# A change to a kernel

A Trainium2 kernel in Tile for eight cores. Each change is traced through the code before it is run; then its result is given, and at the end why.

## The inputs

From the reference program:

~~~python
kernel_name = 'mk_cond_resid_d1_seqx_r4_ac04f9'
~~~

The reference program's inputs, by name, type and shape, before any split over the cores:

~~~text
x: bfloat16 [32, 64, 1024]
cond_512: bfloat16 [32, 128]
L0_cond_weights: bfloat16 [4, 64, 64, 3]
L0_cond_biases: bfloat16 [4, 64]
L0_cond_mod_w: bfloat16 [4, 64, 128]
L0_cond_mod_b: bfloat16 [4, 64]
~~~

## The kernel

This version passes the check below.

~~~python
from contextlib import ExitStack
import concourse.bass as bass
from concourse import mybir
from concourse.libnrt import (
    PhysicalAddress,
    get_dma_mask_from_physical,
    logical_to_physical_core_id,
)
F32 = mybir.dt.float32
BF16 = mybir.dt.bfloat16
ACT = mybir.ActivationFunctionType
OP = mybir.AluOpType
E = mybir.EngineType
L = 1024
PAD = 3
EPS = 1e-8 * 64 * 9
CK = [1.0, 6.0, 15.0, 20.0, 15.0, 6.0, 1.0]
CHUNKS = [(256, 256), (512, 256), (768, 256), (0, 256)]
PIECES = [(252, 516), (516, 772), (772, 1024), (0, 252)]
STORES = [(0, 2, 2, 2), (0, 6, 2, 2), (0, 3, 2, 7), (0, 5, 4, 2), (0, 12, 4, 1)]
STORES += [(1, 2, 4, 1), (1, 6, 6, 1), (1, 12, 4, 1)]
STORES += [(2, 2, 4, 1), (2, 6, 6, 1), (2, 12, 4, 1), (3, 2, 4, 1), (3, 6, 6, 1), (3, 12, 4, 1)]
US = lambda s: range(s[1], s[1] + s[2] * s[3], s[3])
def input_shard_spec():
    ax = ("core_a", "core_b", "hbm")
    return {"x": (ax, None, None), "cond_512": (ax, None)}
def kernel(tc, ins, outs):
    nc = tc.nc
    x, style = ins["x"], ins["cond_512"]
    w, bias = ins["L0_cond_weights"], ins["L0_cond_biases"]
    mw, mb = ins["L0_cond_mod_w"], ins["L0_cond_mod_b"]
    out = outs[0]
    pe, dve, act, pool = nc.tensor, nc.vector, nc.scalar, nc.gpsimd
    H = (slice(0, 64), slice(64, 128))
    with tc.sbuf_pool(name="sb", bufs=1) as sb, tc.psum_pool(name="ps", bufs=1) as ps:
        n_bank, sent = [0], [0]
        def bank(shape, tag):
            n_bank[0] += 1
            return ps.tile(shape, F32, name=f"bk{n_bank[0]}", tag=tag, bufs=1)
        T = lambda shape, dt, name: sb.tile(shape, dt, name=name)
        zero = T([128, 128], BF16, "zero")
        STY = T([128, 128], BF16, "STY")
        MB = T([128, 64], BF16, "MB")
        BI = T([64, 64], BF16, "BI")
        warm = T([128, 1], F32, "warm")
        eps = T([128, 1], F32, "eps")
        mw_sb = T([128, 2, 128], BF16, "mw_sb")
        w_sb = T([128, 4, 192], BF16, "w_sb")
        X = T([128, 2, L], BF16, "X")
        ident = T([128, 128], BF16, "ident")
        I2 = T([128, 64], BF16, "I2")
        CI = T([128, 7, 64], BF16, "CI")
        Y = T([128, 2, L + 2 * PAD], BF16, "Y")
        Ye = T([128, 2, 16], BF16, "Ye")
        Z = T([128, 2, 20], F32, "Z")
        Y2 = T([128, 2, 16], BF16, "Y2")
        Y3 = T([128, 2, 16], F32, "Y3")
        Rcv = [T([128, 7, 2, wd], BF16, f"rcv{j}") for j, (_, wd) in enumerate(CHUNKS)]
        O = [T([128, 2, wd], BF16, f"O{j}") for j, (_, wd) in enumerate(CHUNKS)]
        styT = T([128, 2, 2, 2], BF16, "styT")
        sty8 = styT[:].rearrange("p h a t -> p (h a t)")
        mwT = T([128, 4, 64], BF16, "mwT")
        WT = T([128, 4, 3, 64], BF16, "WT")
        SQ = T([64, 4, 3, 64], BF16, "SQ")
        s2q = T([64, 4, 8], BF16, "s2q")
        s16 = T([128, 4, 4], F32, "s16")
        s_all = T([64, 4, 8], F32, "s_all")
        sq = T([128, 4, 8], F32, "sq")
        dp = T([128, 4, 8], F32, "dp")
        DPOS = {2: 0, 0: 1, 1: 2, 3: 3}
        d16 = lambda l: dp[:, DPOS[l]]
        mbT = T([128, 4], F32, "mbT")
        W1s = T([128, 2, 3, 64], BF16, "W1s")
        WS = T([128, 3, 64], BF16, "WS")
        WS1 = T([128, 3, 64], BF16, "WS1")
        B0 = T([128, 2, 3, 64], BF16, "B0")
        V = T([128, 2, 5, 64], BF16, "V")
        W2c = T([128, 9, 64], BF16, "W2c")
        G = T([128, 2, 7, 64], BF16, "G")
        e23 = T([128, 2], F32, "e23")
        dd = T([128, 2], F32, "dd")
        db = T([128, 2], F32, "db")
        eb0 = T([128, 2, 2], F32, "eb0")
        es = T([128, 2, 2], F32, "es")
        eb = T([128, 2, 2], F32, "eb")
        sv = T([64, 8], BF16, "sv")
        v3 = T([128, 2], F32, "v3")
        v3b = T([128, 2], BF16, "v3b")
        W3f = T([128, 64], F32, "W3f")
        W3s = T([128, 64], BF16, "W3s")
        seen = T([128, 1], F32, "seen")
        XB = T([128, 2, L], F32, "XB")
        XE = T([128, 2, 2, 2], F32, "XE")
        XBe = T([128, 2, 2, 5], BF16, "XBe")
        wv = w[:, :, :, :].rearrange("l o c k -> o l (c k)")
        xv = x[:, :, :].rearrange("(t h) c l -> t (h c) l", h=2)
        wk = lambda rows, l, k: w_sb[rows, l - rows.start // 64].rearrange("p (c k) -> p k c", k=3)[:, k]
        with ExitStack() as stack:
            stack.enter_context(tc.manual_schedule(engines={E.PE, E.DVE, E.Activation, E.Pool, E.SP}))
            S = bank([128, 512], "S")
            E1 = bank([128, 512], "E1")
            pdvw = S[:, 0:256].rearrange("p (l n) -> p l n", l=4)
            pdv = pdvw[:, :, 0:8]
            p_b = S[:, 256:258]
            psvw = E1[:, 0:256].rearrange("p (l n) -> p l n", l=4)
            psv = psvw[:, :, 0:8]
            p_st = E1[:, 256:264].rearrange("p (a h t) -> p a h t", a=2, h=2)
            ec = [b[:, 272:284] for b in (S, E1)]
            ez = [b[:, 300:340].rearrange("p (t s n) -> p t s n", t=2, s=2) for b in (S, E1)]
            e3 = [b[:, 340:364].rearrange("p (t s n) -> p t s n", t=2, s=2) for b in (S, E1)]
            e4 = [b[:, 364:368].rearrange("p (s n) -> p s n", s=2) for b in (S, E1)]
            def smm(dst, lhsT, rhs, start=False, stop=True):
                pe.matmul(dst, lhsT, rhs, start=start, stop=stop, skip_group_check=True)
            def mm2(dst, lhsT, rhs, **kw):
                for c in range(2):
                    pe.matmul(dst[H[c]], lhsT, rhs, **kw)
            def fill(dst, *cols):
                for n in cols:
                    pe.matmul(dst[:, 0:n], zero[:], zero[:, 0:1].to_broadcast([128, n]), start=True, stop=True)
            def fill4(p0, p1, n, rows=(0, 1)):
                for r in rows:
                    for c in range(2):
                        pe.matmul(
                            (p0, p1)[r][H[c], 0:n], zero[H[r], 0:64], zero[H[r], 0:1].to_broadcast([64, n]),
                            start=True, stop=True,
                        )
            dve.memset(STY[:], 0.0)
            dve.memset(zero[:], 0.0)
            dve.memset(MB[:], 0.0)
            dve.memset(eps[:], EPS)
            dve.memset(BI[:], 0.0)
            nc.sync.dma_start(
                out=mw_sb[:], in_=mw[:, :, :].rearrange("l c s -> (l c) s").rearrange("(p a) s -> p a s", a=2)
            )
            nc.scalar.dma_start(out=w_sb[0:64, 2:3], in_=wv[:, 2:3])
            nc.gpsimd.dma_start(out=STY[0:4], in_=style[:, :])
            nc.gpsimd.dma_start(out=MB[0:4], in_=mb[:, :])
            w01 = wv[:, 0:2]
            w01 = bass.AP(w01.tensor, w01.offset, [[64 * 192, 2]] + [list(d) for d in w01.ap])
            nc.sync.dma_start(out=w_sb[:, 0:2], in_=w01)
            nc.sync.dma_start(out=w_sb[0:64, 3:4], in_=wv[:, 3:4])
            nc.sync.dma_start(out=BI[0:4], in_=bias[:, :])
            nc.sync.dma_start(out=X[:, 0], in_=xv[0])
            nc.sync.dma_start(out=X[:, 1], in_=xv[1])
            act.activation(warm[:], zero[:, 0:1], ACT.Sqrt)
            pool.memset(ident[:], 0.0)
            pool.affine_select(
                out=ident[:], in_=ident[:], compare_op=OP.not_equal, fill=1.0,
                base=0, pattern=[[-1, 128]], channel_multiplier=1,
            )
            cc = stack.enter_context(
                tc.collective(
                    replica_groups=[list(range(8))], shared_outs=[r[:] for r in Rcv], sems=len(STORES) + 1
                )
            )
            for ap in (Ye[:], Z[:], Y2[:], Y3[:], Y[:, :, 0:PAD], Y[:, :, L + PAD :]):
                pool.memset(ap, 0.0)
            dve.tensor_tensor(I2[:], ident[:, 0:64], ident[:, 64:128], op=OP.add)
            FB = bank([128, 512], "E0")
            fill(FB, *[256] * 8, 128)
            p_mw = [bank([128, 128], t) for t in ("b0", "b4")]
            for a in range(2):
                pe.matmul(p_mw[a][:], mw_sb[:, a], ident[:], start=True, stop=True)
            fill(FB, 192)
            pe.matmul(p_st[:, 0], STY[:], ident[:, 0:4], start=True, stop=True)
            pe.matmul(p_st[:, 1], STY[:], ident[:, 0:4].rearrange("p (t h) -> p h t", t=2), start=True, stop=True)
            fill(FB, 192)
            mwv = mwT[:].rearrange("p l c -> p (l c)").rearrange("p (q a) -> p a q", a=2)
            act.copy(mwv[:, 1], p_mw[1][:])
            dve.tensor_copy(mwv[:, 0], p_mw[0][:])
            dve.tensor_copy(styT[:].rearrange("p h a t -> p a h t"), p_st)
            for k in range(7):
                dve.tensor_scalar(CI[:, k], I2[:], CK[k] / 32.0, None, op0=OP.mult)
            p_w2, p_w3m = bank([128, 3, 64], "b1"), bank([128, 256], "b2")
            p_w3 = p_w3m[:, 0:192].rearrange("p (k o) -> p k o", k=3)
            p_w01 = bank([128, 2, 3, 64], "b3")
            p_wt = {0: p_w01[:, 0], 1: p_w01[:, 1], 2: p_w2[:], 3: p_w3}
            FB2 = bank([128, 512], "b0")
            p_mb = E1[:, 268:272]
            def w_transpose(l):
                for k in range(3):
                    mm2(p_wt[l][:, k], wk(H[0], l, k), ident[0:64, 0:64], start=True, stop=True)
                    fill4(None, FB2, 64, (1,))
            w_transpose(2)
            def copies(ap, n):
                return bass.AP(ap.tensor, ap.offset, [list(ap.ap[0]), [0, n], list(ap.ap[1])])
            for i, l in enumerate((2, 3, 1, 0)):
                smm(psvw[H[0], l].rearrange("p (b n) -> p b n", n=8), mwT[:, l], copies(sty8, 8), start=(i == 0), stop=False)
                smm(
                    psvw[H[1], l].rearrange("p (b n) -> p b n", n=4), mwT[:, l], copies(sty8[:, 4:8], 16),
                    start=(i == 0), stop=False,
                )
            for c in range(2):
                smm(psv[H[c]], MB[:], ident[:, 0:4].unsqueeze(2).to_broadcast([128, 4, 8]))
            w_transpose(3)
            w_transpose(0)
            act.activation(SQ[:, 2], p_wt[2][0:64], ACT.Square)
            act.activation(s2q[:], psv[0:64], ACT.Square)
            dve.tensor_copy(WT[:, 2], p_wt[2])
            dve.tensor_copy(s16[:], psv[:, :, 0:4])
            dve.tensor_copy(WT[:, 3], p_wt[3])
            dve.tensor_copy(s_all[:], psv[0:64])
            pool.tensor_tensor(
                WS1[:], WT[:, 3], s16[:, 3, 1:2].unsqueeze(2).to_broadcast([128, 3, 64]), op=OP.mult
            )
            pool.tensor_tensor(SQ[:, 3], WT[0:64, 3], WT[0:64, 3], op=OP.mult)
            def demod(l):
                i = DPOS[l]
                for k in range(3):
                    for c, rhs, n in ((0, s2q[:, l], 8), (1, s2q[:, l, 4:8], 4)):
                        smm(
                            pdvw[H[c], i].rearrange("p (b n) -> p b n", n=n), SQ[:, l, k], copies(rhs, 64 // n),
                            start=(l == 2 and k == 0), stop=(k == 2),
                        )
            def root(i0, i1):
                act.activation(sq[:, i0:i1], pdv[:, i0:i1], ACT.Sqrt, bias=eps[:])
            def recip(i0, i1):
                dve.reciprocal(dp[:, i0:i1], sq[:, i0:i1])
            demod(2)
            w_transpose(1)
            root(0, 1)
            act.activation(SQ[:, 0:2], p_w01[0:64], ACT.Square)
            dve.tensor_scalar(WS[:], WT[:, 3], s16[:, 3, 0:1], None, op0=OP.mult)
            dve.reciprocal(dp[:, 0, 0:2], sq[:, 0, 0:2])
            dve.tensor_tensor(e23[:], s16[:, 2, 2:4], s16[:, 1, 2:4], op=OP.mult)
            dve.tensor_scalar(B0[:, 0], WS[:], d16(2)[:, 0:1], None, op0=OP.mult)
            dve.tensor_scalar(B0[:, 1], WS1[:], d16(2)[:, 1:2], None, op0=OP.mult)
            for t in range(2):
                act.activation(W1s[:, t], p_wt[0], ACT.Copy, scale=s16[:, 0, 2 + t : 3 + t])
            pA = bank([128, 5, 64], "b4")
            pB = bank([128, 4, 64], "E0")
            for i, t in enumerate((2, 0, 1)):
                for up in (0, 1):
                    par = (up + t) % 2
                    Ks = list(range(par, 7, 2))
                    pos = (Ks[0] - t + 2 - up) // 2
                    for c in range(2):
                        pe.matmul(
                            (pA, pB)[up][H[c], pos : pos + len(Ks)], wk(H[up], 1, t), CI[H[up], par:7:2],
                            start=(i == 0), stop=(i == 2), skip_group_check=True,
                        )
            def edge_scales(i, l):
                pool.tensor_scalar(eb0[:, i], s16[:, l + 1, 0:2], (0.25, 0.125)[i], None, op0=OP.mult)
                pool.tensor_tensor(
                    es[:, i], eb0[:, i], s16[:, 1, 0:2] if i == 0 else d16(2)[:, 0:2], op=OP.mult
                )
                pool.tensor_scalar(eb[:, i], eb0[:, i], mbT[:, l : l + 1], None, op0=OP.mult)
            def xb(j, t, eng):
                a, b = CHUNKS[j][0], sum(CHUNKS[j])
                if eng is act:
                    act.activation(XB[:, t, a:b], X[:, t, a:b], ACT.Identity, bias=mbT[:, 3:4])
                else:
                    eng.tensor_scalar(XB[:, t, a:b], X[:, t, a:b], mbT[:, 3:4], None, op0=OP.add)
            for c in range(2):
                smm(p_mb[H[c]], BI[:], ident[0:64, 0:4])
            demod(0)
            demod(1)
            root(1, 3)
            dve.tensor_copy(mbT[:], p_mb)
            dve.tensor_copy(W2c[:, 0:5], pA[:])
            act.copy(W2c[:, 5:9], pB[:])
            dve.reciprocal(dp[:, 1:3, 0:2], sq[:, 1:3, 0:2])
            pool.tensor_tensor(W3f[:], WT[:, 3, 0], WT[:, 3, 1], op=OP.add)
            pool.tensor_tensor(W3s[:], W3f[:], WT[:, 3, 2], op=OP.add)
            pool.tensor_scalar(sv[:], s_all[:, 2], mbT[0:64, 1:2], None, op0=OP.mult)
            pool.tensor_tensor(dd[:], d16(0)[:, 0:2], d16(1)[:, 0:2], op=OP.mult)
            pool.tensor_scalar(db[:], d16(1)[:, 0:2], mbT[:, 0:1], None, op0=OP.mult)
            xe_src = X[:].rearrange("p t (a b) -> p t a b", b=2)[:, :, 0:512:511]
            pool.tensor_scalar(XE[:], xe_src, mbT[:, 3:4], None, op0=OP.add)
            pV = [bank([128, 5, 64], t) for t in ("b0", "b2")]
            for t3 in range(3):
                for r in range(2):
                    for c in range(2):
                        pe.matmul(
                            pV[r][H[c], t3 : t3 + 3], wk(H[r], 2, t3), B0[H[r], c],
                            start=(t3 == 0), stop=(t3 == 2), skip_group_check=True,
                        )
            def conv1_taps(j, p, qs):
                c0, c1 = PIECES[j]
                for q in qs:
                    lo, hi = max(c0, -q), min(c1, L - q)
                    for r in range(2):
                        for c in range(2):
                            pe.matmul(
                                p[r][H[c], lo - c0 : hi - c0], W1s[H[r], c, q + 1], X[H[r], c, lo + q : hi + q],
                                start=(q == 0), stop=(q == 1), skip_group_check=True,
                            )
            def conv1(j, tags, qs=(0, -1, 1)):
                p = [bank([128, 512], t) for t in tags]
                conv1_taps(j, p, qs)
                return p
            pc = [bank([128, 512], t) for t in ("b1", "b3")]
            fill4(*pc, 128)
            conv1_taps(0, pc, (0, -1, 1))
            for k in range(3):
                for c in range(2):
                    smm(p_b[H[c]], WT[0:64, 2, k], sv[:, 4 * c : 4 * c + 2], stop=(k == 2))
            demod(3)
            fill4(pc[0][:, 272:], pc[1][:, 272:], 240)
            def v_evac(s0):
                dve.tensor_scalar(V[:, 0, s0:5:2], pV[0][:, s0:5:2], e23[:, 0:1], None, op0=OP.mult)
                act.activation(V[:, 1, s0:5:2], pV[1][:, s0:5:2], ACT.Copy, scale=e23[:, 1:2])
            v_evac(0)
            v_evac(1)
            dve.scalar_tensor_tensor(v3[:], p_b, 2.0, d16(2)[:, 0:2], op0=OP.mult, op1=OP.mult)
            pool.tensor_scalar(v3[:], v3[:], mbT[:, 2:3], None, op0=OP.add)
            pool.tensor_tensor(v3b[:], v3[:], s16[:, 3, 0:2], op=OP.mult)
            xb(0, 0, pool)
            edge_scales(0, 1)
            def conv1_out(j, p, both=False):
                c0, c1 = PIECES[j]
                src = [p[r][:, 0 : c1 - c0] for r in range(2)]
                dst = [Y[:, r, PAD + c0 : PAD + c1] for r in range(2)]
                if not both:
                    dve.tensor_scalar(dst[0], src[0], dd[:, 0:1], db[:, 0:1], op0=OP.mult, op1=OP.add)
                for r in range(0 if both else 1, 2):
                    act.activation(dst[r], src[r], ACT.Identity, scale=dd[:, r : r + 1], bias=db[:, r : r + 1])
            pG = [bank([128, 7, 64], t) for t in ("b4", "E0")]
            us = [-2, 0, 2, 4, 6, -1, 1, 3, 5]
            for i, u in enumerate(us):
                s0 = u % 2
                ns = 3 if s0 == 0 else 2
                q0 = (s0 + u - 4) // 2 + 3
                for r in range(2):
                    for c in range(2):
                        pe.matmul(
                            pG[r][H[c], q0 : q0 + ns], W2c[H[r], i], V[H[r], c, s0:5:2],
                            start=(i == 0), stop=(i == 8), skip_group_check=True,
                        )
            conv1_out(0, pc)
            root(3, 4)
            pc1 = conv1(1, ("b0", "b2"))
            fill4(pc1[0][:, 272:], pc1[1][:, 272:], 160)
            for qs in (slice(2, 4), slice(0, 2), slice(4, 6), slice(6, 7)):
                dve.tensor_copy(G[:, 0, qs], pG[0][:, qs])
                act.copy(G[:, 1, qs], pG[1][:, qs])
            dve.reciprocal(dp[:, 3, 2:4], sq[:, 3, 2:4])
            conv1_out(1, pc1)
            xb(0, 1, act)
            xb(1, 0, pool)
            dve.tensor_copy(seen[:], XB[:, 0, CHUNKS[0][0] : CHUNKS[0][0] + 1])
            def main(j, tags):
                c0, wd = CHUNKS[j]
                p = [bank([128, wd], t) for t in tags]
                for r in range(2):
                    for c in range(2):
                        pe.matmul(
                            p[r][H[c]], W3s[H[r]], v3b[H[r], c : c + 1].to_broadcast([64, wd]), start=True, stop=False
                        )
                for i, q in enumerate((3, 2, 0, 1, 4, 5, 6)):
                    for r in range(2):
                        for c in range(2):
                            pe.matmul(
                                p[r][H[c]], G[H[r], c, q], Y[H[r], c, c0 + q : c0 + q + wd],
                                start=False, stop=(i == 6),
                            )
                return p
            def finish(j, p, ts=(0, 1)):
                c0, wd = CHUNKS[j]
                lo, hi = (2 if c0 == 0 else 0), (wd - 2 if c0 + wd == L else wd)
                for r in ts:
                    dve.scalar_tensor_tensor(
                        O[j][:, r, lo:hi], p[r][:, lo:hi], d16(3)[:, 2 + r : 3 + r], XB[:, r, c0 + lo : c0 + hi],
                        op0=OP.mult, op1=OP.add,
                    )
            def rcv_part(s):
                j, u, n, step = s
                return Rcv[j][:].rearrange("p r t c -> p (r t) c")[:, u - 2 : u - 2 + step * (n - 1) + 1 : step]
            def send(j, t0=0, t1=2, last=False):
                sem = lambda r: next(cc.sems[i] for i, s in enumerate(STORES) if s[0] == j and 2 * r + t0 in US(s))
                sent[0] += 1
                for arm in tc.SwitchCoreId([E.Pool], n=256):
                    rank = arm.logical % 8
                    node = arm.node_id_4
                    phys = [logical_to_physical_core_id(arm.logical - rank + i, node) for i in range(8)]
                    if rank:
                        mask = get_dma_mask_from_physical(phys[rank], phys[0])
                        pa = PhysicalAddress.from_phys(phys[0], node_id=node)
                        cc.remote_dma(
                            Rcv[j][:, rank - 1, t0:t1], O[j][:, t0:t1], remote_sem=sem(rank),
                            pid=pa.pnc, routing_id=pa.rid,
                            dma_engine_mask=mask, local_sem=cc.sems[-1],
                        )
                        if last:
                            cc.wait_inc(
                                cc.sems[-1], sent[0] * mask.bit_count(),
                                acquire_for_writing=[o[:] for o in O], block_collective=True,
                            )
                    else:
                        cc.wait_entry_barrier(synchronizes=[Rcv[j][:, :, t0:t1]])
                        if j == 1:
                            c0, wd = CHUNKS[j]
                            pool.dma_start(out=ov[:, 0:2, c0 : c0 + wd], in_=O[j][:])
                        for i, s in enumerate(STORES):
                            if s[0] == j and max(u % 2 for u in US(s)) == t1 - 1:
                                n = 0
                                for r in range(1, 8):
                                    parts = sum(2 * r + t in US(s) for t in range(2)) // (1 if j == 0 else 2)
                                    n += parts * get_dma_mask_from_physical(phys[r], phys[0]).bit_count()
                                cc.wait_inc(cc.sems[i], n, acquire=[rcv_part(s)])
            ov = out[:, :, :].rearrange("(q h) c l -> (h c) q l", h=2)
            pid, pid_act = nc.sync.partition_id(), nc.scalar.partition_id()
            def store_own(j, on_act=False):
                c0, wd = CHUNKS[j]
                eng, me = (nc.scalar, pid_act) if on_act else (nc.sync, pid)
                eng.dma_start(out=ov[:, 0:2, c0 : c0 + wd], in_=O[j][:], cond=(me == 0))
            def store(i, on_act=False):
                j, u, n, step = STORES[i]
                c0, wd = CHUNKS[j]
                eng, me = (nc.scalar, pid_act) if on_act else (nc.sync, pid)
                dst = ov[:, u : u + step * (n - 1) + 1 : step, c0 : c0 + wd]
                eng.dma_start(out=dst, in_=rcv_part(STORES[i]), cond=(me == 0))
            def scale_edge(dst, src, i, n):
                for r in range(2):
                    for t in range(2):
                        d_ = sides(dst[:, t : t + 1])[H[r], 0]
                        s_, sc, bi = src[r][H[r], t, :, 0:n], es[H[r], i, t : t + 1], eb[H[r], i, t : t + 1]
                        if r:
                            act.activation(d_, s_, ACT.Identity, scale=sc, bias=bi)
                        else:
                            dve.tensor_scalar(d_, s_, sc, bi, op0=OP.mult, op1=OP.add)
            def blur(dst, src4, n, nm):
                a = T([128, 2, 2, n], F32, nm + "a")
                b = T([128, 2, 2, n], F32, nm + "b")
                dve.tensor_tensor(a[:], src4[:, :, :, 1 : 1 + n], src4[:, :, :, 2 : 2 + n], op=OP.add)
                dve.tensor_tensor(b[:], src4[:, :, :, 0:n], src4[:, :, :, 3 : 3 + n], op=OP.add)
                dve.scalar_tensor_tensor(dst, a[:], 3.0, b[:], op0=OP.mult, op1=OP.add)
            sides = lambda ap: ap.rearrange("p t (s e) -> p t s e", s=2)
            p0 = main(0, ("b1", "b3"))
            for i, q in enumerate((0, -1, 1)):
                n, o_ = (6, 0) if q == 0 else (5, (1 - q) // 2)
                for r in range(2):
                    for c in range(2):
                        src = X[H[r], c, o_ + q : o_ + q + n]
                        src = bass.AP(src.tensor, src.offset, [list(src.ap[0]), [1018, 2], [1, n]])
                        smm(
                            ec[r][H[c]].rearrange("p (s n) -> p s n", s=2)[:, :, o_ : o_ + n], W1s[H[r], c, q + 1],
                            src, stop=(i == 2),
                        )
            for t in range(2):
                act.activation(Ye[:, t, 1:13], ec[t], ACT.Identity, scale=dd[:, t : t + 1], bias=db[:, t : t + 1])
            xb(1, 1, act)
            for t in range(2):
                finish(0, p0, (t,))
                send(0, t, t + 1)
            edge_scales(1, 2)
            store_own(0, on_act=True)
            store(0)
            store(2)
            store(3)
            store(4)
            p1 = main(1, ("b4", "E0"))
            for r in range(2):
                for k, o_, n, a in ((0, 0, 5, 1), (2, 0, 5, 0), (1, 1, 4, 1)):
                    pe.matmul(
                        ez[r][H[r], :, :, o_ : o_ + 2 * n - 1 : 2], wk(H[r], 1, k), sides(Ye[:])[H[r], :, :, a : a + n],
                        start=(r == 1 and k == 0), stop=(k == 1), skip_group_check=True,
                    )
            xb(2, 0, act)
            pc = conv1(2, ("b0", "b2"))
            finish(1, p1)
            send(1)
            store(1, on_act=True)
            conv1_out(2, pc)
            scale_edge(Z[:, :, 1:19], ez, 0, 9)
            for i in range(5, 8):
                store(i)
            blur(sides(Y2[:, :, 1:15]), sides(Z[:]), 7, "b2")
            pc = conv1(3, ("b1", "b3"))
            conv1_out(3, pc, both=True)
            p2 = main(2, ("b0", "b2"))
            for r in range(2):
                for k in range(3):
                    pe.matmul(
                        e3[r][H[r]], WT[H[r], 2, k], sides(Y2[:])[H[r], :, :, k : k + 6],
                        start=False, stop=(k == 2), skip_group_check=True,
                    )
            xb(2, 1, act)
            finish(2, p2, (0,))
            scale_edge(Y3[:, :, 2:14], e3, 1, 6)
            blur(XBe[:], sides(Y3[:]), 5, "b3")
            p3 = main(3, ("b4", "E0"))
            finish(2, p2, (1,))
            xb(3, 0, act)
            xb(3, 1, act)
            for k in range(3):
                for r in range(2):
                    for c in range(2):
                        pe.matmul(
                            e4[r][H[c]], WT[H[r], 3, k], XBe[H[r], c, :, k : k + 3 : 2],
                            start=(r == 1 and k == 0), stop=(k == 2), skip_group_check=True,
                        )
            def edge_out(sd, j, a):
                for r in range(2):
                    dve.scalar_tensor_tensor(
                        O[j][:, r, a : a + 2], e4[r][:, sd], d16(3)[:, 2 + r : 3 + r], XE[:, r, sd],
                        op0=OP.mult, op1=OP.add,
                    )
            edge_out(1, 2, CHUNKS[2][1] - 2)
            send(2)
            store_own(2)
            store(8)
            edge_out(0, 3, 0)
            finish(3, p3)
            send(3, last=True)
            store_own(3)
            for i in range(9, len(STORES)):
                store(i)
~~~

## The check

Each version is built for the chip and then run in the instruction-level simulator with its race detector on. The run must end, and the outputs must be finite and agree with the reference within bounds. A version can fail by a data race, a semaphore race, a deadlock, NaN or inf, wrong values, a read of memory that it has not written, or a refusal by the build. The simulator fills memory that was never written with NaN and refuses most reads of bytes that still belong to an earlier tile. Tile gives a tile its slot at its first write; tiles of one tag take their slots in the order in which the code first writes them, while other ready work may be reordered; a deadlock over slots is found when the kernel is built.

## Change 1, to the kernel above

~~~diff
--- before.py
+++ after.py
@@ -88,6 +88,7 @@
         v3b = T([128, 2], BF16, "v3b")
         W3f = T([128, 64], F32, "W3f")
         W3s = T([128, 64], BF16, "W3s")
+        D3 = T([128, 64], BF16, "D3")
         seen = T([128, 1], F32, "seen")
         XB = T([128, 2, L], F32, "XB")
         XE = T([128, 2, 2, 2], F32, "XE")
@@ -245,8 +246,8 @@
                     es[:, i], eb0[:, i], s16[:, 1, 0:2] if i == 0 else d16(2)[:, 0:2], op=OP.mult
                 )
                 pool.tensor_scalar(eb[:, i], eb0[:, i], mbT[:, l : l + 1], None, op0=OP.mult)
-            def xb(j, t, eng):
-                a, b = CHUNKS[j][0], sum(CHUNKS[j])
+            def xb(j, t, eng, a=0, b=256):
+                a, b = CHUNKS[j][0] + a, CHUNKS[j][0] + min(b, CHUNKS[j][1])
                 if eng is act:
                     act.activation(XB[:, t, a:b], X[:, t, a:b], ACT.Identity, bias=mbT[:, 3:4])
                 else:
@@ -260,13 +261,11 @@
             dve.tensor_copy(W2c[:, 0:5], pA[:])
             act.copy(W2c[:, 5:9], pB[:])
             dve.reciprocal(dp[:, 1:3, 0:2], sq[:, 1:3, 0:2])
+            pool.tensor_scalar(sv[:], s_all[:, 2], mbT[0:64, 1:2], None, op0=OP.mult)
             pool.tensor_tensor(W3f[:], WT[:, 3, 0], WT[:, 3, 1], op=OP.add)
-            pool.tensor_tensor(W3s[:], W3f[:], WT[:, 3, 2], op=OP.add)
-            pool.tensor_scalar(sv[:], s_all[:, 2], mbT[0:64, 1:2], None, op0=OP.mult)
             pool.tensor_tensor(dd[:], d16(0)[:, 0:2], d16(1)[:, 0:2], op=OP.mult)
             pool.tensor_scalar(db[:], d16(1)[:, 0:2], mbT[:, 0:1], None, op0=OP.mult)
-            xe_src = X[:].rearrange("p t (a b) -> p t a b", b=2)[:, :, 0:512:511]
-            pool.tensor_scalar(XE[:], xe_src, mbT[:, 3:4], None, op0=OP.add)
+            pool.tensor_tensor(W3s[:], W3f[:], WT[:, 3, 2], op=OP.add)
             pV = [bank([128, 5, 64], t) for t in ("b0", "b2")]
             for t3 in range(3):
                 for r in range(2):
@@ -302,10 +301,12 @@
                 act.activation(V[:, 1, s0:5:2], pV[1][:, s0:5:2], ACT.Copy, scale=e23[:, 1:2])
             v_evac(0)
             v_evac(1)
+            root(3, 4)
             dve.scalar_tensor_tensor(v3[:], p_b, 2.0, d16(2)[:, 0:2], op0=OP.mult, op1=OP.mult)
             pool.tensor_scalar(v3[:], v3[:], mbT[:, 2:3], None, op0=OP.add)
             pool.tensor_tensor(v3b[:], v3[:], s16[:, 3, 0:2], op=OP.mult)
-            xb(0, 0, pool)
+            xb(0, 0, pool, 0, 128)
+            xb(0, 1, pool, 128, 256)
             edge_scales(0, 1)
             def conv1_out(j, p, both=False):
                 c0, c1 = PIECES[j]
@@ -328,7 +329,7 @@
                             start=(i == 0), stop=(i == 8), skip_group_check=True,
                         )
             conv1_out(0, pc)
-            root(3, 4)
+            dve.tensor_scalar(D3[:], I2[:], sq[:, 3, 2:3], None, op0=OP.mult)
             pc1 = conv1(1, ("b0", "b2"))
             fill4(pc1[0][:, 272:], pc1[1][:, 272:], 160)
             for qs in (slice(2, 4), slice(0, 2), slice(4, 6), slice(6, 7)):
@@ -336,8 +337,10 @@
                 act.copy(G[:, 1, qs], pG[1][:, qs])
             dve.reciprocal(dp[:, 3, 2:4], sq[:, 3, 2:4])
             conv1_out(1, pc1)
-            xb(0, 1, act)
+            xb(0, 1, act, 0, 128)
             xb(1, 0, pool)
+            xe_src = X[:].rearrange("p t (a b) -> p t a b", b=2)[:, :, 0:512:511]
+            pool.tensor_scalar(XE[:], xe_src, mbT[:, 3:4], None, op0=OP.add)
             dve.tensor_copy(seen[:], XB[:, 0, CHUNKS[0][0] : CHUNKS[0][0] + 1])
             def main(j, tags):
                 c0, wd = CHUNKS[j]
@@ -346,6 +349,12 @@
                     for c in range(2):
                         pe.matmul(
                             p[r][H[c]], W3s[H[r]], v3b[H[r], c : c + 1].to_broadcast([64, wd]), start=True, stop=False
+                        )
+                if j == 0:
+                    for c in range(2):
+                        pe.matmul(
+                            p[0][H[c], 128:256], D3[H[c]], X[H[c], 0, c0 + 128 : c0 + 256],
+                            start=False, stop=False, skip_group_check=True,
                         )
                 for i, q in enumerate((3, 2, 0, 1, 4, 5, 6)):
                     for r in range(2):
@@ -355,9 +364,9 @@
                                 start=False, stop=(i == 6),
                             )
                 return p
-            def finish(j, p, ts=(0, 1)):
+            def finish(j, p, ts=(0, 1), b=256):
                 c0, wd = CHUNKS[j]
-                lo, hi = (2 if c0 == 0 else 0), (wd - 2 if c0 + wd == L else wd)
+                lo, hi = (2 if c0 == 0 else 0), (wd - 2 if c0 + wd == L else b)
                 for r in ts:
                     dve.scalar_tensor_tensor(
                         O[j][:, r, lo:hi], p[r][:, lo:hi], d16(3)[:, 2 + r : 3 + r], XB[:, r, c0 + lo : c0 + hi],
@@ -437,12 +446,16 @@
                             ec[r][H[c]].rearrange("p (s n) -> p s n", s=2)[:, :, o_ : o_ + n], W1s[H[r], c, q + 1],
                             src, stop=(i == 2),
                         )
+            act.activation(
+                O[0][:, 0, 128:256], p0[0][:, 128:256], ACT.Identity, scale=d16(3)[:, 2:3], bias=mbT[:, 3:4]
+            )
             for t in range(2):
                 act.activation(Ye[:, t, 1:13], ec[t], ACT.Identity, scale=dd[:, t : t + 1], bias=db[:, t : t + 1])
             xb(1, 1, act)
-            for t in range(2):
-                finish(0, p0, (t,))
-                send(0, t, t + 1)
+            finish(0, p0, (0,), 128)
+            send(0, 0, 1)
+            finish(0, p0, (1,))
+            send(0, 1, 2)
             edge_scales(1, 2)
             store_own(0, on_act=True)
             store(0)
~~~

### Trace

1. The diff, hunk by hunk.
   - New SBUF tile `D3` [128,64] bf16.
   - `xb` takes column bounds within a chunk.
   - Pool order: `sv` first, `W3s` after `db`; `XE` leaves this place.
   - `root(3, 4)` moves to just after `v_evac`.
   - `xb(0,0,pool)` is cut to columns 0..128; `xb(0,1,pool,128,256)` is added.
   - `D3 = I2 * sq[:,3,2:3]` is put on DVE after `conv1_out(0, pc)`.
   - `xb(0,1,act)` is cut to 0..128; `XE` is placed after `xb(1,0,pool)`.
   - `main(0)` gains two matmuls into `p[0][H[c],128:256]` (tag b1).
   - `finish` gains `b`.
   - An ACT instruction writes `O[0][:,0,128:256]`; finish and send of chunk 0 are unrolled.

2. Is every byte of `XB` and `O[0]` written before its read? Chunk 0 is columns 256..511. `XB[:,0,256:384]` comes from Pool, `XB[:,1,384:512]` from Pool and `XB[:,1,256:384]` from ACT. `XB[:,0,384:512]` is no longer written. `finish(0,p0,(0,),128)` has lo=0, hi=128, because 512 is not L, and reads `XB[:,0,256:384]`. `finish(0,p0,(1,))` reads 256..511 of t=1, both halves written. `seen` reads column 256. For chunk 3 (c0=0) lo=2, hi=256; for chunk 2 (768) hi=254; for chunk 1 hi=256. `O[0][:,0]` is 0..127 from DVE plus 128..255 from ACT. Nothing is left unwritten.

3. Is the moved `root(3, 4)` fed? It reads `pdv[:,3:4]` in S, written by `demod(3)`, which is issued on PE after the p_b matmuls and needs `SQ[:,3]` from Pool, issued long before. `sq[:,3]` is then read by D3 on DVE and by `dve.reciprocal(dp[:, 3, 2:4], ...)`. PE waits for neither before `demod(3)`, so there is no cycle. `WT` and `mbT` precede the reordered Pool lines; `p_b` needs `sv`, now earlier. `XE` is first read in `edge_out`, much later, and Pool reaches it before any `send`. Order holds.

4. Does the new residual compute the right sample? `X[H[h], t]` holds sample (t,h). conv1 puts input `X[H[r], c]` at `Y[H[c], r]`; main reads `Y[H[r], c]` and writes `p[r][H[c]]`, which is sample t=r, h=c. So `p[0][H[c]]` must receive `X[H[c],0]`, as the new line has. `I2` is two stacked 64×64 identities, so `D3[64c+i, o]` is `sq[64c+i,3,2]` where i=o. The ACT line multiplies by `d16(3)[:,2:3]`, the reciprocal of that element, and adds `mbT[:,3:4]`. The result is conv·d + X + bias. Rounding sq to bf16 costs a few parts in a thousand of X, which is already bf16. The formula is right.

5. Are the accumulate bits right? The W3s matmuls use `start=True` over all 256 columns of both halves of `p[0]`; D3 uses `start=False` on 128..255 and adds; the seven taps add after it. No bits are cleared in between. Shapes are 64×64 stationary and 64×128 moving, both bf16. Arithmetic closes.

6. Can ACT and DVE meet on bank b1? ACT reads `p0[0][:,128:256]` and DVE then reads `p0[0][:,0:128]`, a same-bank pair of two engines on one tile. Tile serializes such a pair, so a semaphore orders DVE after ACT. `send(0,0,1)` reads `O[0][:,0:1]`, which depends on both writers. The next b1 tile, in `conv1(3, ("b1","b3"))`, waits for both readers. Closed by that dependency.

7. Which PE row tiles write bank b1? Until now `p[r][H[c]]` is always fed from `H[r]`: W3s by `W3s[H[r]]`, taps by `G[H[r], c, q]`. Bank b1 (`p[0]`) sees row tile 0 only and b3 sees row tile 64 only. The same pairing appears in conv1, pV, pG, ec, ez, e3, e4 and `fill4`, where row r fills `(p0, p1)[r]`.

8. The added loop by hand. c=0: `D3[0:64]`, `X[0:64,...]` into `p[0][0:64]`, PE tile (0,0). c=1: `D3[64:128]`, `X[64:128,...]` into `p[0][64:128]`, PE tile (64,64). The second is a row-64 matmul writing b1, the bank otherwise owned by row 0. Neighbours on the queue: W3s (0,0)→b1, (0,64)→b1, (64,0)→b3, (64,64)→b3, then D3 (0,0)→b1, D3 (64,64)→b1, then taps (0,0)→b1 and (0,64)→b1.

9. Does anything separate D3 c=1 from its row-0 neighbours? D3 c=0 and c=1 occupy disjoint tiles and write one bank, in different quadrants. The tap G(r=0,c=1), tile (0,64), writes `p[0][64:128, 0:256]`, including the very bytes of D3 c=1, from a different row tile. Matmuls on different row groups run concurrently about 4 ns apart, according to the Trainium skill on TensorE. It also gives in-order start and end, so the wall-clock overlap here is narrow: G(0,64) follows G(0,0), which shares a tile with D3 c=0.

10. Is that narrowness a guarantee? The Trainium skill on PSUM says that different row tiles cannot access one bank at the same time, that software must synchronize them, and that two such writes of one tiling mode into one bank and quadrant raise a collision. Tile gives two TensorE instructions only queue order, and excepts row tiles from its bank safety. No wait is printed between D3 c=1 and G(0,64); both are on one PE queue with operands ready, and `skip_group_check=True` concerns groups, not order. The suspicion stays open as an unordered write pair on bank b1, partitions 64..127.

11. Remaining places. The ACT instruction has AP scale and AP bias, both fp32 [128,1], reading PSUM and writing bf16 SBUF, which is legal. D3's DVE operands start at partition 0. D3 adds 128 bytes per partition and the dropped work frees no slot. Sends keep two calls for chunk 0, so `sent` and the `wait_inc` counts do not move.

12. Weighing. Values, coverage, semaphores and cross-engine order close. What remains is the row-64 matmul into the bank that row-0 matmuls write directly before and after, with nothing but queue order between them. Whether the detector flags every such pair or only true overlap in time is not settled by the lines, which leaves a real chance of a pass. The forecast is a PSUM bank conflict between row tiles in `main(0)`.

Verdict before the run: it fails with a data race (chance of passing: 37 in 100).

### Result

The version failed with a data race.

~~~text
concourse.bass_interp.WorkerRaceCondition: Worker process crashed during simulation: 1 (exit code 1), 2 (exit code 1), 3 (exit code 1), 4 (exit code 1), 5 (exit code 1), 6 (exit code 1), 7 (exit code 1), 8 (exit code 1)
Worker 1 raised bass_rust.PsumBankConflict: PSUM bank conflict (core 0): PE WRITE(bk20_481) and the earlier PE WRITE(bk20_481) both use PSUM bank 5, partitions 64-95, and nothing orders them: the earlier instruction is PE instruction #406 and engine PE is only synchronized with PE instructions through #298. PSUM collision: two Tensor Engine matmuls from different row tiles (stationary operands at SBUF partitions 0 and 64, tiling mode 64x64) write the same PSUM bank quadrant (partitions 64-127 and 64-127) without ordering. The PE array runs different row tiles of one tiling mode concurrently; o [cut]
Prior Instruction I-484 :  PE Matmult out=[dt.float32@bk20_481_set+16384:[[256, 64], [1, 256]]] in=[dt.bfloat16@v3b_150_set+1:[[2, 64], [0, 256]], dt.bfloat16@W3s_152_set:[[64, 64], [1, 64]]] start_tensor_calc=True stop_tensor_calc=False tile_size=(64, 64) tile_position=(0, 64) ldweights=False  layer=timed_kernel
Current Instruction I-488 :  PE Matmult out=[dt.float32@bk20_481_set+16512:[[256, 64], [1, 128]]] in=[dt.bfloat16@X_108_set+131456:[[2048, 64], [1, 128]], dt.bfloat16@D3_153_set+4096:[[64, 64], [1, 64]]] start_tensor_calc=False stop_tensor_calc=False tile_size=(64, 64) tile_position=(64, 64) ldweights=False  layer=timed_kernel
Prior Instruction Traceback:
File "kernel.py", line 438, in kernel
p0 = main(0, ("b1", "b3"))
File "kernel.py", line 350, in main
pe.matmul(
E
~~~

## Trying a fix

Steps 8 to 10 found it: the message pairs the W3s matmul I-484, tile (0, 64), PE #406, with D3's c=1 matmul I-488, tile (64, 64), on `bk20_481`, bank 5. A repair needs a row-0 start: one 128-row diagonal of `ident` serves both halves.

~~~diff
--- before.py
+++ after.py
@@ -89,5 +89,5 @@
         W3f = T([128, 64], F32, "W3f")
         W3s = T([128, 64], BF16, "W3s")
-        D3 = T([128, 64], BF16, "D3")
+        D3 = T([128, 128], BF16, "D3")
         seen = T([128, 1], F32, "seen")
         XB = T([128, 2, L], F32, "XB")
@@ -330,5 +330,5 @@
                         )
             conv1_out(0, pc)
-            dve.tensor_scalar(D3[:], I2[:], sq[:, 3, 2:3], None, op0=OP.mult)
+            dve.tensor_scalar(D3[:], ident[:], sq[:, 3, 2:3], None, op0=OP.mult)
             pc1 = conv1(1, ("b0", "b2"))
             fill4(pc1[0][:, 272:], pc1[1][:, 272:], 160)
@@ -352,9 +352,8 @@
                         )
                 if j == 0:
-                    for c in range(2):
-                        pe.matmul(
-                            p[0][H[c], 128:256], D3[H[c]], X[H[c], 0, c0 + 128 : c0 + 256],
-                            start=False, stop=False, skip_group_check=True,
-                        )
+                    pe.matmul(
+                        p[0][:, 128:256], D3[:], X[:, 0, c0 + 128 : c0 + 256],
+                        start=False, stop=False, skip_group_check=True,
+                    )
                 for i, q in enumerate((3, 2, 0, 1, 4, 5, 6)):
                     for r in range(2):
~~~

The single matmul starts at row 0, like every other writer of b1, so no row-64 tile touches that bank. Its diagonal gives each output partition `sq` times its own `X`, the same sum as before. `D3` grows by 128 bytes per partition, which fits. The remaining risk is the change from 64x64 tiles to 128x128 and back inside one accumulation, or a fault in the ACT and DVE split that the first one hid; both look small. Chance of passing: 86 in 100.

The patched version passed the check.

The run confirms that one 128-row matmul in place of the pair removes the conflict and that the values stay within bounds; the patched version was not run on a chip. The patch cures the fault and adds no wait. It keeps the whole change. The words "A repair needs a row-0 start" are too strict: a wait that orders the row-64 matmul against the row-0 writers of its quadrant would meet the same rule. No other printed place needs mending. The other hunks passed only together, so none is proven alone.

## Why change 1 failed

The deciding rule comes from the message ("The PE array runs different row tiles of one tiling mode concurrently") and from the Trainium skill on PSUM, which leaves that ordering to software. The lines in `main` were protected before the change because `p[r]` is fed from `H[r]`, so each bank there has one row tile.

A chip is at risk too: the skill page measures error 1004 for such writes at 4 or more columns, and these have 256 and 128. Whether the two overlap in time on a chip was not tested.

The trace in hindsight. The forecast was right, and steps 8 to 10 decided it.

Of the row-0 writers of the same quadrants, step 9 follows only the later one, the tap G(0,64). The reported pair is the earlier one, W3s (0,64), which step 8 lists and step 12 covers with "directly before and after". The tap pair is likely also unordered, but the message does not name it.

Step 7 is false in "b3 sees row tile 64 only": `p_w01` has tag b3, and `w_transpose(0)` and `w_transpose(1)` write it from `wk(H[0], l, k)`, row tile 0. The statement holds for `p[1]`.

The failing run settles step 12's doubt for this pair: the detector reported it on missing order.

To carry over. When a row-tiled matmul is added, check that its operands start at the same SBUF partition as those of the other matmuls of that tiling mode writing its PSUM bank quadrant, or that a wait orders it against them, since queue order does not separate different row tiles.
